# Per-buffer completion semaphores for the attention phase's running-sum chunk stores

A Trainium2 kernel in raw Bass, reviewed for correctness before it was run.

## The reference

~~~python
import numpy as np
import jax
import jax.numpy as jnp
def _softmax(x, axis=-1):
    return jax.nn.softmax(x, axis=axis)
def _gelu(x):
    return jax.nn.gelu(x, approximate=True)
def _silu(x):
    return jax.nn.silu(x)
def _sigmoid(x):
    return jax.nn.sigmoid(x)
def _layernorm(x, axis=-1, eps=1e-05):
    m = jnp.mean(x, axis=axis, keepdims=True)
    v = jnp.var(x, axis=axis, keepdims=True)
    return (x - m) / jnp.sqrt(v + eps)
def _scatter_add(tgt, idx, src, axis=0):
    return tgt.at[idx].add(src)
def _segment_sum(src, seg, n):
    return jax.ops.segment_sum(src, seg, n)
kernel_name = 'mk_gnn_ffn_d1_gnn_r8_df4d04'
def setup_inputs(seed: int=0):
    np.random.seed(seed)
    _w = jnp.asarray
    def _rec_inputs():
        import jax
        import jax.numpy as jnp
        _gk = jax.random.key(seed)
        x = -0.0003713 + 1 * jax.random.normal(jax.random.fold_in(_gk, 1), (12500, 256), jnp.float32)
        src = jax.random.randint(jax.random.fold_in(_gk, 2), (200000,), 0, 12500, jnp.int32)
        dst = jax.random.randint(jax.random.fold_in(_gk, 3), (200000,), 0, 12500, jnp.int32)
        _o = jnp.argsort(dst, stable=True)
        src = src[_o]
        dst = dst[_o]
        return (x, src, dst)
    x, src, dst = _rec_inputs()
    def _L0_gnn_setup():
        import jax, jax.numpy as jnp
        import numpy as np
        N, E = (6250, 100000)
        IN_C, HID_C, OUT_C = (256, 256, 256)
        def _gcn_prep(edge_index, n_nodes):
            src = jnp.concatenate([edge_index[0], jnp.arange(n_nodes, dtype=edge_index.dtype)])
            dst = jnp.concatenate([edge_index[1], jnp.arange(n_nodes, dtype=edge_index.dtype)])
            deg = jax.ops.segment_sum(jnp.ones_like(dst, dtype=jnp.float32), dst, num_segments=n_nodes)
            deg_inv_sqrt = jnp.where(deg > 0, jax.lax.rsqrt(jnp.maximum(deg, 1.0)), 0.0)
            norm = deg_inv_sqrt[src] * deg_inv_sqrt[dst]
            return (src, dst, norm)
        def _gcn_layer(x, src, dst, norm, W, b, n_nodes):
            h = x @ W
            msg = h[src] * norm[:, None]
            out = jax.ops.segment_sum(msg, dst, num_segments=n_nodes)
            return out + b
        key = jax.random.key(seed)
        ks = jax.random.split(key, 8)
        x_piece = jax.random.normal(ks[0], (N, IN_C), dtype=jnp.float32)
        edge_index_piece = jax.random.randint(ks[1], (2, E), 0, N, dtype=jnp.int64)
        batch = jnp.zeros((N,), dtype=jnp.int64)
        def glorot(k, fan_in, fan_out):
            s = jnp.sqrt(6.0 / (fan_in + fan_out)).astype(jnp.float32)
            return jax.random.uniform(k, (fan_in, fan_out), jnp.float32, -s, s)
        return {'x_piece': x_piece, 'edge_index_piece': edge_index_piece, 'batch': batch, 'W1': glorot(ks[2], IN_C, HID_C), 'b1': jnp.zeros((HID_C,), jnp.float32), 'W2': glorot(ks[3], HID_C, HID_C), 'b2': jnp.zeros((HID_C,), jnp.float32), 'W3': glorot(ks[4], HID_C, OUT_C), 'b3': jnp.zeros((OUT_C,), jnp.float32)}
    _L0_gnn_all = _L0_gnn_setup()
    _L0_gnn_in = {k: v for k, v in _L0_gnn_all.items() if k in ('W1', 'b1', 'W2', 'b2', 'W3', 'b3')}
    del _L0_gnn_all
    def _L0_ffn_setup():
        import jax, jax.numpy as jnp
        import numpy as np
        B, N, D = (16, 512, 256)
        NUM_EXPERTS, TOP_K, HEADS = (4, 2, 4)
        N_EDGES = 131072
        LN_EPS = 1e-05
        def _layernorm(x, g, b):
            mu = x.mean(-1, keepdims=True)
            var = ((x - mu) ** 2).mean(-1, keepdims=True)
            return (x - mu) * jax.lax.rsqrt(var + LN_EPS) * g + b
        def _forward(x, edge_index, W_gat, att_src, att_dst, b_gat, ln_gamma, ln_beta, W1, b1, W2, b2):
            Bc, Nc, Dc = x.shape
            M = Bc * Nc
            x_flat = x.reshape(M, Dc)
            h = (x_flat @ W_gat).reshape(M, HEADS, NUM_EXPERTS)
            loops = jnp.arange(M, dtype=edge_index.dtype)
            src = jnp.concatenate([edge_index[0], loops])
            dst = jnp.concatenate([edge_index[1], loops])
            a_src = (h * att_src).sum(-1)
            a_dst = (h * att_dst).sum(-1)
            e = jax.nn.leaky_relu(a_src[src] + a_dst[dst], negative_slope=0.2)
            e_max = jax.ops.segment_max(e, dst, num_segments=M)
            ee = jnp.exp(e - e_max[dst])
            denom = jax.ops.segment_sum(ee, dst, num_segments=M)
            alpha = ee / (denom[dst] + 1e-16)
            msg = h[src] * alpha[:, :, None]
            agg = jax.ops.segment_sum(msg, dst, num_segments=M).reshape(M, HEADS * NUM_EXPERTS) + b_gat
            scores = _layernorm(agg, ln_gamma, ln_beta).reshape(M, HEADS, NUM_EXPERTS).mean(1)
            scores = scores.reshape(Bc, Nc, NUM_EXPERTS)
            topk_s, topk_i = jax.lax.top_k(scores, TOP_K)
            w = jax.nn.softmax(topk_s, axis=-1)
            out = jnp.zeros_like(x)
            for ei in range(NUM_EXPERTS):
                g = jnp.where(topk_i == ei, w, 0.0).sum(-1)
                hh = jax.nn.gelu(x @ W1[ei] + b1[ei], approximate=False)
                out = out + g[..., None] * (hh @ W2[ei] + b2[ei])
            return out
        key = jax.random.key(seed)
        ks = jax.random.split(key, 8)
        s = 0.05
        return {'x': jax.random.normal(ks[0], (B, N, D), jnp.float32), 'W_gat': jax.random.normal(ks[1], (D, HEADS * NUM_EXPERTS), jnp.float32) * s, 'att_src': jax.random.normal(ks[2], (HEADS, NUM_EXPERTS), jnp.float32) * s, 'att_dst': jax.random.normal(ks[3], (HEADS, NUM_EXPERTS), jnp.float32) * s, 'b_gat': jnp.zeros((HEADS * NUM_EXPERTS,), jnp.float32), 'ln_gamma': jnp.ones((HEADS * NUM_EXPERTS,), jnp.float32), 'ln_beta': jnp.zeros((HEADS * NUM_EXPERTS,), jnp.float32), 'W1': jax.random.normal(ks[4], (NUM_EXPERTS, D, 2 * D), jnp.float32) * s, 'b1': jnp.zeros((NUM_EXPERTS, 2 * D), jnp.float32), 'W2': jax.random.normal(ks[5], (NUM_EXPERTS, 2 * D, D), jnp.float32) * s, 'b2': jnp.zeros((NUM_EXPERTS, D), jnp.float32), 'edge_index': jax.random.randint(ks[6], (2, N_EDGES), 0, B * N, jnp.int32)}
    _L0_ffn_all = _L0_ffn_setup()
    _L0_ffn_in = {k: v for k, v in _L0_ffn_all.items() if k in ('W_gat', 'att_src', 'att_dst', 'b_gat', 'ln_gamma', 'ln_beta', 'W1', 'b1', 'W2', 'b2', 'edge_index')}
    del _L0_ffn_all
    return {'x': x, 'src': src, 'dst': dst, 'L0_gnn_W1': _L0_gnn_in['W1'], 'L0_gnn_b1': _L0_gnn_in['b1'], 'L0_gnn_W2': _L0_gnn_in['W2'], 'L0_gnn_b2': _L0_gnn_in['b2'], 'L0_gnn_W3': _L0_gnn_in['W3'], 'L0_gnn_b3': _L0_gnn_in['b3'], 'L0_ffn_W_gat': _L0_ffn_in['W_gat'], 'L0_ffn_att_src': _L0_ffn_in['att_src'], 'L0_ffn_att_dst': _L0_ffn_in['att_dst'], 'L0_ffn_b_gat': _L0_ffn_in['b_gat'], 'L0_ffn_ln_gamma': _L0_ffn_in['ln_gamma'], 'L0_ffn_ln_beta': _L0_ffn_in['ln_beta'], 'L0_ffn_W1': _L0_ffn_in['W1'], 'L0_ffn_b1': _L0_ffn_in['b1'], 'L0_ffn_W2': _L0_ffn_in['W2'], 'L0_ffn_b2': _L0_ffn_in['b2'], 'L0_ffn_edge_index': _L0_ffn_in['edge_index']}
def reference(x, src, dst, L0_gnn_W1, L0_gnn_b1, L0_gnn_W2, L0_gnn_b2, L0_gnn_W3, L0_gnn_b3, L0_ffn_W_gat, L0_ffn_att_src, L0_ffn_att_dst, L0_ffn_b_gat, L0_ffn_ln_gamma, L0_ffn_ln_beta, L0_ffn_W1, L0_ffn_b1, L0_ffn_W2, L0_ffn_b2, L0_ffn_edge_index):
    import jax
    import jax.numpy as jnp
    def _L0_gnn_ref(x_piece, edge_index_piece, batch, W1, b1, W2, b2, W3, b3):
        import jax, jax.numpy as jnp
        import numpy as np
        N, E = (6250, 100000)
        IN_C, HID_C, OUT_C = (256, 256, 256)
        def _gcn_prep(edge_index, n_nodes):
            src = jnp.concatenate([edge_index[0], jnp.arange(n_nodes, dtype=edge_index.dtype)])
            dst = jnp.concatenate([edge_index[1], jnp.arange(n_nodes, dtype=edge_index.dtype)])
            deg = jax.ops.segment_sum(jnp.ones_like(dst, dtype=jnp.float32), dst, num_segments=n_nodes)
            deg_inv_sqrt = jnp.where(deg > 0, jax.lax.rsqrt(jnp.maximum(deg, 1.0)), 0.0)
            norm = deg_inv_sqrt[src] * deg_inv_sqrt[dst]
            return (src, dst, norm)
        def _gcn_layer(x, src, dst, norm, W, b, n_nodes):
            h = x @ W
            msg = h[src] * norm[:, None]
            out = jax.ops.segment_sum(msg, dst, num_segments=n_nodes)
            return out + b
        n_nodes = x_piece.shape[0]
        src, dst, norm = _gcn_prep(edge_index_piece, n_nodes)
        x = _gcn_layer(x_piece, src, dst, norm, W1, b1, n_nodes)
        x = jax.nn.gelu(x)
        x = _gcn_layer(x, src, dst, norm, W2, b2, n_nodes)
        x = jax.nn.gelu(x)
        x = _gcn_layer(x, src, dst, norm, W3, b3, n_nodes)
        return x
    def _L0_ffn_ref(x, W_gat, att_src, att_dst, b_gat, ln_gamma, ln_beta, W1, b1, W2, b2, edge_index):
        import jax, jax.numpy as jnp
        import numpy as np
        B, N, D = (16, 512, 256)
        NUM_EXPERTS, TOP_K, HEADS = (4, 2, 4)
        N_EDGES = 131072
        LN_EPS = 1e-05
        def _layernorm(x, g, b):
            mu = x.mean(-1, keepdims=True)
            var = ((x - mu) ** 2).mean(-1, keepdims=True)
            return (x - mu) * jax.lax.rsqrt(var + LN_EPS) * g + b
        def _forward(x, edge_index, W_gat, att_src, att_dst, b_gat, ln_gamma, ln_beta, W1, b1, W2, b2):
            Bc, Nc, Dc = x.shape
            M = Bc * Nc
            x_flat = x.reshape(M, Dc)
            h = (x_flat @ W_gat).reshape(M, HEADS, NUM_EXPERTS)
            loops = jnp.arange(M, dtype=edge_index.dtype)
            src = jnp.concatenate([edge_index[0], loops])
            dst = jnp.concatenate([edge_index[1], loops])
            a_src = (h * att_src).sum(-1)
            a_dst = (h * att_dst).sum(-1)
            e = jax.nn.leaky_relu(a_src[src] + a_dst[dst], negative_slope=0.2)
            e_max = jax.ops.segment_max(e, dst, num_segments=M)
            ee = jnp.exp(e - e_max[dst])
            denom = jax.ops.segment_sum(ee, dst, num_segments=M)
            alpha = ee / (denom[dst] + 1e-16)
            msg = h[src] * alpha[:, :, None]
            agg = jax.ops.segment_sum(msg, dst, num_segments=M).reshape(M, HEADS * NUM_EXPERTS) + b_gat
            scores = _layernorm(agg, ln_gamma, ln_beta).reshape(M, HEADS, NUM_EXPERTS).mean(1)
            scores = scores.reshape(Bc, Nc, NUM_EXPERTS)
            topk_s, topk_i = jax.lax.top_k(scores, TOP_K)
            w = jax.nn.softmax(topk_s, axis=-1)
            out = jnp.zeros_like(x)
            for ei in range(NUM_EXPERTS):
                g = jnp.where(topk_i == ei, w, 0.0).sum(-1)
                hh = jax.nn.gelu(x @ W1[ei] + b1[ei], approximate=False)
                out = out + g[..., None] * (hh @ W2[ei] + b2[ei])
            return out
        return _forward(x, edge_index, W_gat, att_src, att_dst, b_gat, ln_gamma, ln_beta, W1, b1, W2, b2)
    edge_index = jnp.stack([src, dst])
    batch0 = jnp.zeros((12500,), jnp.int32)
    x = x + _L0_gnn_ref(_layernorm(x, axis=-1), edge_index, batch0, L0_gnn_W1, L0_gnn_b1, L0_gnn_W2, L0_gnn_b2, L0_gnn_W3, L0_gnn_b3)
    x = x + _L0_ffn_ref(_layernorm(x, axis=-1)[None], L0_ffn_W_gat, L0_ffn_att_src, L0_ffn_att_dst, L0_ffn_b_gat, L0_ffn_ln_gamma, L0_ffn_ln_beta, L0_ffn_W1, L0_ffn_b1, L0_ffn_W2, L0_ffn_b2, L0_ffn_edge_index)[0]
    return x
_drawn_inputs = setup_inputs
def setup_inputs(seed=0):
    import zlib
    import numpy as np
    out = dict(_drawn_inputs(seed))
    spreads = {'L0_gnn_b1': (0.0, 0.1),
     'L0_gnn_b2': (0.0, 0.1),
     'L0_gnn_b3': (0.0, 0.1),
     'L0_ffn_b_gat': (0.0, 0.1),
     'L0_ffn_ln_gamma': (1.0, 0.2),
     'L0_ffn_ln_beta': (0.0, 0.1),
     'L0_ffn_b1': (0.0, 0.1),
     'L0_ffn_b2': (0.0, 0.1)}
    factors = {}
    for name, (base, spread) in spreads.items():
        noise = np.random.default_rng([zlib.crc32(name.encode()), seed]).standard_normal(out[name].shape)
        drawn = base * np.exp(spread * noise) if base else spread * noise
        out[name] = jnp.asarray(drawn.astype(out[name].dtype))
    for name, factor in factors.items():
        out[name] = (out[name] * factor).astype(out[name].dtype)
    return out
~~~

## The kernel before

This version failed with a semaphore race:

~~~text
SemaphoreRace: Activation (I-14297) waits for semaphore $110 chunk_out >= 16, which can be met by Activation (I-13999) (incremented it to 16) and also by Activation (I-14149) (incremented it to 32): on hardware the wait may pass after either.
~~~

Parts that the change does not touch are left out, as marked.

~~~python
from contextlib import ExitStack
import concourse.bass as bass
from concourse import mybir
ALU = mybir.AluOpType
ACT = mybir.ActivationFunctionType
F32 = mybir.dt.float32
BF16 = mybir.dt.bfloat16
I32 = mybir.dt.int32
AX = mybir.AxisListType
P = 128
U = 16
SRC_BITS = 14
NO_DST = 255
BIG = -3.0e38
KEY_BASE = 1 << 30
EPS = 1e-5
def steps_for(edges, blocks):
    unit = P
    need = -(-edges // P) + blocks - 1
    return -(-need // unit) * unit
class Chain:
    def __init__(self, eng, sem):
# ... lines 23 to 27 left out
def build(nc, x, src, dst, gnn_w, gnn_b, w_gat, att_src, att_dst, b_gat, ln_gamma, ln_beta,
          ew1, eb1, ew2, eb2, edges2, out):
    N, D = x.shape
    NB = -(-N // P)
    TAIL = N - (NB - 1) * P
    KD = D // P
    NE, _, HID = ew1.shape
    KH = HID // P
    HE = w_gat.shape[1]
    NH = HE // NE
    GW = HE + 2 * NH
    RW = HE + 2 * NH
    CH = HE + NH
# ... lines 41 to 43 left out
    PAIRS = NB // 2
    EXT = 32
    assert E2 == P * COLS2 and COLS2 == 1024
    assert NB % 2 == 0 and N < 1 << SRC_BITS
    table = nc.dram_tensor("feature_table", (NB * P, D), F32).ap()
    gat_table = nc.dram_tensor("attention_table", (NB * P, GW), F32).ap()
    x1_dram = nc.dram_tensor("x_after_gnn", (NB * P, D), F32).ap()
    xnt_dram = nc.dram_tensor("x_normed_t", (NB, P, KD * P), F32).ap()
    list_dram = nc.dram_tensor("edge_list", (P * S1, 1), I32).ap()
    blk_dram = nc.dram_tensor("step_block", (S1,), I32).ap()
    first_dram = nc.dram_tensor("target_scores_at_first_edges", (E2 + NB * P, NH), F32).ap()
    run_dram = nc.dram_tensor("running_sums_of_edges", (E2 + P, RW), F32).ap()
    y_dram = nc.dram_tensor("expert_rows", (NB * P, NE, D), F32).ap()
    with ExitStack() as ctx:
        def sb(name, shape, dt=F32):
            return ctx.enter_context(nc.sbuf_tensor(name, shape, dt))
        phase_sems = []
        def sem(name):
            s = nc.alloc_semaphore(name=name)
            phase_sems.append(s)
            return s
        def end_phase():
            with nc.Block() as block:
                @block.gpsimd
                def _(pool):
                    for s in phase_sems:
                        pool.sem_clear(s)
            for s in phase_sems:
                nc.release_semaphore(s)
            phase_sems.clear()
        ps = ctx.enter_context(nc.psum_tensor("ps", [P, 8, 512], F32))
# ... lines 75 to 95 left out
        HG = sb("HG", [P, NB, GW])
# ... lines 97 to 111 left out
        s_held = ctx.enter_context(nc.semaphore("held"))
# ... lines 113 to 137 left out
        with nc.Block() as block:
            @block.gpsimd
            def _(pool):
                nc.gpsimd.iota(iota[:], pattern=[[1, P]], base=0, channel_multiplier=0,
                               allow_small_or_imprecise_dtypes=True)
# ... lines 143 to 150 left out
                nc.gpsimd.memset(lower[:], 1.0).then_inc(s_iota, 1)
                pool.wait_ge(s_iota, 1)
                nc.gpsimd.affine_select(out=ident[:], in_=ident[:], compare_op=ALU.not_equal, fill=1.0,
                                        base=0, pattern=[[-1, P]], channel_multiplier=1)
# ... lines 155 to 167 left out
        unsorted_i = sb("unsorted_flag", [P, 1], I32)
        def scatter_records(pool, rows, flat, records, target, s_stg, s_half, g0, g1):
            def half(g, h):
                nc.gpsimd.tensor_copy(stage[0:rows, h], flat[0:rows, bass.ds(g * (2 * U) + h * U, U)])
# ... lines 172 to 178 left out
            for h in range(2):
                half(g0, h)
                pool.wait_ge(s_stg, g0 * 2 + h + 1)
                scatter(h)
            with pool.Fori(g0 + 1, g1) as g:
                for h in range(2):
                    hold(pool, s_half[h], g * (16 * U))
                    half(g, h)
                    hold(pool, s_stg, g * 2 + (h + 1))
                    scatter(h)
            for h in range(2):
                pool.wait_ge(s_half[h], g1 * 16 * U)
        iota_rep = work[:, 0:P * U // 2].bitcast(BF16).rearrange("p (m u) -> p m u", u=U)
        hot_bf = onehot[:].rearrange("p a u m -> p (a u m)").bitcast(BF16).rearrange("p (a x) -> p a x", a=4)
# ... lines 193 to 218 left out
        def order_second():
# ... lines 220 to 224 left out
            C = COLS2
# ... lines 226 to 234 left out
            HALVES = C // U
# ... lines 236 to 239 left out
            with nc.Block() as block:
# ... lines 241 to 247 left out
                @block.gpsimd
                def _(pool):
                    nc.gpsimd.iota(dump, pattern=[[P, NB]], base=E2, channel_multiplier=1,
                                   allow_small_or_imprecise_dtypes=True)
# ... lines 252 to 407 left out
        def group(src_ap, dst_ap, rows, cols, S):
            i = 0
            E = rows * cols
# ... lines 411 to 424 left out
            TC = -(-E // P)
            TJ = -(-TC // P)
# ... lines 427 to 437 left out
            HALVES = cols // U
# ... lines 439 to 515 left out
            end_phase()
            s_run = sem("running_counts" + n)
            (s_cnt, s_pre, s_d, s_flat, s_padm, s_pad, s_stg, s_tick, s_list) = (
                sem(c + n) for c in ("counted", "prefix_done", "dve_chain", "places_done", "pads_made", "pads_stored",
                                     "scatter_staged", "pool_tick", "list_in"))
            s_half = [sem(f"scattered{h}" + n) for h in range(2)]
            flat = dst_i
            def general(eng, run):
                flag = eng.value_load(unsorted_i[0:1, 0:1], min_val=0, max_val=1)
                with eng.If(flag > 0):
                    run()
            with nc.Block() as block:
                @block.sync
                def _(sp):
                    def run():
                        sp.wait_ge(s_padm, 1)
                        sp.dma_start(list_dram.rearrange("(p s) a -> p (s a)", p=P), pads).then_inc(s_pad, 16)
                        for h in range(2):
                            sp.wait_ge(s_half[h], 16 * U * (HALVES // 2))
                        sp.dma_start(listed, list_dram.rearrange("(p s) a -> p (s a)", p=P)).then_inc(s_list, 16)
                    general(sp, run)
                @block.vector
                def _(dve):
                    def run():
                        link = Chain(dve, s_d)
                        nc.vector.memset(pads, NO_DST << SRC_BITS).then_inc(s_padm, 1)
# ... lines 542 to 545 left out
                        with dve.Fori(0, NB // 2) as g:
                            for a in range(2):
                                nc.vector.tensor_scalar(hot[a][0:rows], blk_f[0:rows],
                                                        iota[0:rows, bass.ds(g * 2 + a, 1)], None,
                                                        ALU.is_equal).then_inc(s_run, 1)
                            for a in range(2):
                                dve.wait_ge(s_run, a + 1)
                                nc.vector.tensor_tensor_scan(cum[a][0:rows], hot[a][0:rows], hot[a][0:rows],
                                                             base[0:rows, bass.ds(g * 2 + a, 1)],
                                                             ALU.add, ALU.bypass).then_inc(s_run, 1)
                            for a in range(2):
                                dve.wait_ge(s_run, a * 2 + 3)
                                nc.vector.copy_predicated(pos[0:rows], hot[a][0:rows].bitcast(mybir.dt.uint16),
                                                          cum[a][0:rows]).then_inc(s_run, 1)
                            dve.wait_ge(s_run, 6)
                            dve.sem_clear(s_run)
                        link(nc.vector.tensor_copy(dst_i[0:rows], pos[0:rows]))
                        link(nc.vector.tensor_scalar(blk_i[0:rows], dst_i[0:rows], 7, None, ALU.logical_shift_right))
# ... lines 564 to 573 left out
                        link(nc.vector.tensor_copy(dloc[i][:, 0:S], pads))
                    general(dve, run)
                @block.tensor
                def _(pe):
                    def run():
                        pe.wait_ge(s_cnt, NB + 2)
                        nc.tensor.matmul(ps[:, 0, NB:2 * NB], lower[0:rows], cnt[0:rows], start=True,
                                         stop=True).then_inc(s_pre, 1)
                    general(pe, run)
                @block.gpsimd
                def _(pool):
                    def run():
                        pool.wait_ge(s_flat, 1)
                        pool.wait_ge(s_pad, 16)
                        scatter_records(pool, rows, flat, src_i, list_dram, s_stg, s_half, 0, HALVES // 2)
                    general(pool, run)
            end_phase()
            s_laid, s_m, s_r, s_f, s_tp, s_tc = (sem(c) for c in ("laid_out", "raw_cleared", "raw_in", "raw_floats", "turned", "turned_copied"))
# ... lines 592 to 594 left out
            assert tail > 0 and TJ * P <= 4 * 512
            def sorted_case(eng, run):
                flag = eng.value_load(unsorted_i[0:1, 0:1], min_val=0, max_val=1)
                with eng.If(flag < 1):
                    run()
            with nc.Block() as block:
                @block.sync
                def _(sp):
                    def run():
                        sp.wait_ge(s_m, 1)
                        for a, v in enumerate((src_ap, dst_ap)):
# ... lines 606 to 609 left out
                            sp.dma_start(raw[a][rest:rest + 1, full:full + tail],
                                         v[(full + rest) * P:E].rearrange("(t p) -> t p", t=1)).then_inc(s_r, 16)
                    sorted_case(sp, run)
                @block.vector
                def _(dve):
                    def run():
                        nc.vector.memset(raw[0][:, full:full + P], 0)
                        nc.vector.memset(raw[1][:, full:full + P], 1 << 20).then_inc(s_m, 1)
# ... lines 618 to 625 left out
                        with dve.Fori(0, NB) as b:
# ... lines 627 to 629 left out
                            with dve.Fori(q0, q1, EXT) as s:
# ... lines 631 to 635 left out
                                dve.sem_clear(s_laid)
                    sorted_case(dve, run)
                @block.tensor
                def _(pe):
                    def run():
                        pe.wait_ge(s_f, 1)
                        for a in range(2):
# ... lines 643 to 645 left out
                        mm.then_inc(s_tp, 1)
                    sorted_case(pe, run)
            end_phase()
        rows1 = 125
        order_second()
        group(src, dst, rows1, E1 // rows1, S1)
        CHUNKS = 7
        PER = NB // CHUNKS
# ... lines 654 to 706 left out
        HV = S1 // U
        LAPS = HV // 4
        Q = 4
        QH = U // Q
# ... lines 711 to 719 left out
        def aggregate(l):
# ... lines 721 to 729 left out
            with nc.Block() as block:
# ... lines 731 to 740 left out
                @block.gpsimd
                def _(pool):
                    def gather(m, r):
                        pool.wait_ge(s_stg, m + 1)
                        pool.sem_inc(s_tick, 1)
                        pool.wait_ge(s_used, m + 1)
                        pool.sem_inc(s_tick, 1)
                        for k in range(U):
                            nc.gpsimd.indirect_dma_start(
                                out=ring[:, r % 2, k], out_offset=None, in_=table,
                                in_offset=bass.IndirectOffsetOnAxis(ap=stage4[r][:, k:k + 1], axis=0),
                            ).then_inc(s_row[r % 2][k // Q], 16)
                    halves(pool, gather)
                @block.tensor
                def _(pe):
# ... lines 756 to 981 left out
            @block.sync
            def _(sp):
                for r in range(2):
                    sp.sem_inc(s_xo[r], 16)
                def store(n, r):
                    hold(sp, s_xt, n + 3)
                    sp.dma_start(xnt_dram[bass.ds(n * 2, 2)].rearrange("a p f -> p a f"), zt[:, r]).then_inc(s_xo[r], 16)
                skewed(sp, PAIRS, (0, store))
                for r in range(2):
                    sp.wait_ge(s_xo[r], 16 * ((PAIRS + 1 - r) // 2 + 1))
                sp.wait_ge(s_g, 1)
                sp.dma_start(gat_table.rearrange("(b p) f -> p b f", p=P), HG[:]).then_inc(s_go, 16)
                sp.wait_ge(s_go, 16)
        end_phase()
        CC = P
        NC = COLS2 // CC
        at = [0]
        def area(*shape):
            n = 1
            for d in shape:
                n *= d
            a = acc[:, at[0]:at[0] + n]
            at[0] += n
            names = "abcd"[:len(shape)]
            return a.rearrange(f"p ({' '.join(names)}) -> p {' '.join(names)}", **dict(zip(names[1:], shape[1:])))
        rows = area(2, CC, GW)
        run = area(2, CC, RW)
        ade = area(NH, COLS2)
        z, e, top = area(NH, CC), area(NH, CC), area(NH, CC + 1)
        pw = area(2, NH, CC)
        xs = area(HE, CC)
        yst = area(4, 2, D)
        tails = area(3, CH)
        ends_m, ends_s = area(P + 1), area(P + 1)
        ends_e, ends_x, ends_t = area(2, P), area(P), area(P)
        fix, fixed = area(RW), area(RW)
        fix_m, fix_e = area(NH), area(2, NH)
        fix_t = area(2, CH)
        assert at[0] <= NB * D
        node_rows = rows.rearrange("p a b c -> p (a b c)")[:, 0:NB * RW].rearrange("p (b f) -> p b f", f=RW)
        first_rows = run.rearrange("p a b c -> p (a b c)")[:, 0:COLS2 * NH].rearrange("p (c f) -> p c f", f=NH)
        first_lead = fix
        w1 = onehot[:].rearrange("p a u m -> p (a u m)").rearrange("p (e k n) -> p e k n", e=NE, k=KD)
        w2 = work[:, 0:NE * KH * D].rearrange("p (e k n) -> p e k n", e=NE, k=KH)
        o = NE * KH * D
        b2 = work[:, o:o + NE * D].rearrange("p (e n) -> p e n", e=NE)
        o += NE * D
        xt = work[:, o:o + 2 * 2 * D].rearrange("p (r a k n) -> p r a k n", r=2, a=2, k=KD)
        o += 2 * 2 * D
        hid = work[:, o:o + 2 * KH * 2 * P].rearrange("p (r k n) -> p r k n", r=2, k=KH)
        assert o + 2 * KH * 2 * P <= 2 * U * D
        b1 = eb1_sb[:].rearrange("p (e k) -> p e k", e=NE)
        s_put, s_lead = sem("first_scores_put"), sem("lead_rows_in")
        s_rows = [sem(f"edge_rows_in{r}") for r in range(2)]
        s_took, s_first, s_ade = sem("edge_rows_used"), sem("first_scores_in"), sem("target_scores_spread")
        s_sc, s_exp, s_run, s_out = sem("scores"), sem("exps"), sem("chunk_done"), sem("chunk_out")
        s_top, s_fixrow, s_fixput, s_node = sem("tops_copied"), sem("fix_rows_in"), sem("fix_rows_out"), sem("node_rows_in")
        s_tail, s_tailt, s_ende, s_endt, s_fixd, s_fixe, s_fixo = (sem(c) for c in (
            "tails_ready", "tails_turned", "ends_scores", "ends_exps", "ends_turned", "fix_scores", "fix_exps"))
        s_end2, s_fixed = sem("ends_to_turn"), sem("fix_done")
        s_c = sem("edge_chain")
        s_ew = sem("expert_weights")
        s_xt = [sem(f"xn_t_in{r}") for r in range(2)]
        s_yo = [sem(f"y_out{r}") for r in range(4)]
        s_up, s_gl, s_dn, s_yc = (sem(c) for c in ("up_done", "gelu_done", "down_done", "expert_stored"))
        FIRST, PER_CHUNK = 4, 6
        def schedule(pair, chunk):
            for g in range(FIRST):
                pair(g)
            done = FIRST
            for i in range(NC):
                for g in range(done, min(done + PER_CHUNK, PAIRS)):
                    pair(g)
                done = min(done + PER_CHUNK, PAIRS)
                chunk(i)
            assert done == PAIRS
        with nc.Block() as block:
            @block.gpsimd
            def _(pool):
                for b in range(NB):
                    nc.gpsimd.indirect_dma_start(
                        out=first_dram, out_offset=bass.IndirectOffsetOnAxis(ap=put_at[:, b:b + 1], axis=0),
                        in_=HG[:, b, CH:GW], in_offset=None).then_inc(s_put, 16)
                nc.gpsimd.indirect_dma_start(
                    out=first_lead, out_offset=None, in_=gat_table,
                    in_offset=bass.IndirectOffsetOnAxis(ap=lead[:, 0:1], axis=0)).then_inc(s_lead, 16)
                for i in range(NC):
                    if i >= 2:
                        pool.wait_ge(s_took, i - 1)
                    for c in range(CC):
                        nc.gpsimd.indirect_dma_start(
                            out=rows[:, i % 2, c], out_offset=None, in_=gat_table,
                            in_offset=bass.IndirectOffsetOnAxis(ap=idx[1][:, i * CC + c:i * CC + c + 1], axis=0),
                        ).then_inc(s_rows[i % 2], 16)
                pool.wait_ge(s_out, 16 * NC)
                nc.gpsimd.indirect_dma_start(
                    out=fix, out_offset=None, in_=run_dram,
                    in_offset=bass.IndirectOffsetOnAxis(ap=lead[:, 1:2], axis=0)).then_inc(s_fixrow, 16)
                pool.wait_ge(s_fixed, 1)
                nc.gpsimd.indirect_dma_start(
                    out=run_dram, out_offset=bass.IndirectOffsetOnAxis(ap=lead[:, 2:3], axis=0),
                    in_=fixed, in_offset=None).then_inc(s_fixput, 16)
                pool.wait_ge(s_fixput, 16)
                for b in range(NB):
                    nc.gpsimd.indirect_dma_start(
                        out=node_rows[:, b], out_offset=None, in_=run_dram,
                        in_offset=bass.IndirectOffsetOnAxis(ap=take_at[:, b:b + 1], axis=0)).then_inc(s_node, 16)
                pool.wait_ge(s_node, 16 * NB)
            @block.sync
            def _(sp):
                sp.dma_start(w1, ew1.rearrange("e (k p) n -> p e k n", p=P)).then_inc(s_ew, 16)
                sp.dma_start(w2, ew2.rearrange("e (k p) n -> p e k n", p=P)).then_inc(s_ew, 16)
                sp.dma_start(b1, eb1.rearrange("e (k p) -> p e k", p=P), allow_slow_non_contiguous=True).then_inc(s_ew, 16)
                sp.dma_start(b2.rearrange("p e n -> p (e n)"), eb2.rearrange("(a e) n -> a (e n)", a=1).broadcast_to([P, NE * D])).then_inc(s_ew, 16)
                def load(g):
                    sp.dma_start(xt[:, g % 2].rearrange("p a k n -> p a (k n)"),
                                 xnt_dram[g * 2:g * 2 + 2].rearrange("a p f -> p a f")).then_inc(s_xt[g % 2], 16)
                load(0)
                load(1)
                for g in range(PAIRS):
                    for x in range(NE):
                        if x == 0 and g >= 1 and g + 1 < PAIRS:
                            sp.wait_ge(s_up, g * NE)
                            load(g + 1)
                        sp.wait_ge(s_yc, g * NE + x + 3)
                        sp.dma_start(y_dram[g * 2 * P:(g * 2 + 2) * P, x].rearrange("(a p) f -> p a f", p=P),
                                     yst[:, x]).then_inc(s_yo[x], 16)
                for x in range(NE):
                    sp.wait_ge(s_yo[x], 16 * PAIRS)
            @block.tensor
            def _(pe):
                pe.wait_ge(s_ew, 64)
                def down(g, x):
                    pe.wait_ge(s_gl, g * NE + (x + 3))
                    pe.wait_ge(s_yc, g * NE + (x + 1))
                    for a in range(2):
                        to = ps[:, 4 + x % 2, a * D:(a + 1) * D]
                        for m in range(KH):
                            mm = nc.tensor.matmul(to, hid[:, x % 2, m, a * P:(a + 1) * P], w2[:, x, m],
                                                  start=(m == 0), stop=(m == KH - 1), skip_group_check=True)
                    mm.then_inc(s_dn, 1)
                def body(g, r, uses):
                    pe.wait_ge(s_xt[r], uses * 16)
                    for x in range(NE):
                        pe.wait_ge(s_gl, g * NE + (x + 1))
                        for m in range(KH):
                            for k in range(KD):
                                mm = nc.tensor.matmul(
                                    ps[:, 2 * (x % 2) + m // 2, (m % 2) * 2 * P:(m % 2 + 1) * 2 * P],
                                    w1[:, x, k, m * P:(m + 1) * P], xt[:, r, :, k],
                                    start=(k == 0), stop=(k == KD - 1), skip_group_check=True)
                        mm.then_inc(s_up, 1)
                        if x > 0:
                            down(g, x - 1)
                    down(g, NE - 1)
                with pe.Fori(0, (PAIRS - 1) // 2) as q:
                    for r in range(2):
                        body(q * 2 + r, r, q + 1)
                body(PAIRS - 1, 0, (PAIRS - 1) // 2 + 1)
                pe.wait_ge(s_tail, 1)
                for j in range(3):
                    mm = nc.tensor.transpose(ps[0:CH, 6, j * P:(j + 1) * P], tails[:, j], ident[:])
                mm.then_inc(s_tailt, 1)
                pe.wait_ge(s_end2, 1)
                nc.tensor.transpose(ps[:, 7, 0:CH], ends_s[0:CH, 0:P], ident[0:CH, 0:CH])
                nc.tensor.transpose(ps[:, 7, CH:2 * CH], ends_m[0:CH, 0:P], ident[0:CH, 0:CH]).then_inc(s_fixd, 1)
            @block.scalar
            def _(act):
                act.wait_ge(s_ew, 64)
                act.sem_inc(s_gl, 2)
                def pair(g):
                    if g == FIRST + 1:
                        act.wait_ge(s_put, 16 * NB)
                        act.dma_start(first_rows, first_dram[0:E2].rearrange("(p c) f -> p c f", p=P)).then_inc(s_first, 16)
                    for x in range(NE):
                        act.wait_ge(s_up, g * NE + x + 1)
                        if g * NE + x >= 2:
                            act.wait_ge(s_dn, g * NE + x - 1)
                        for m in range(KH):
                            ge = nc.scalar.activation(hid[:, x % 2, m], ps[:, 2 * (x % 2) + m // 2, (m % 2) * 2 * P:(m % 2 + 1) * 2 * P],
                                                      ACT.Gelu, bias=b1[:, x, m:m + 1])
                        ge.then_inc(s_gl, 1)
                def chunk(i):
                    act.wait_ge(s_sc, i + 1)
                    nc.scalar.activation(pw[:], pw[:], ACT.Exp).then_inc(s_exp, 1)
                    if i >= 2:
                        act.wait_ge(s_out, 16 * (i - 1))
                    nc.scalar.copy(run[:, i % 2, :, CH:RW].rearrange("p c h -> p h c"), top[:, :, 1:CC + 1]).then_inc(s_top, 1)
                    act.wait_ge(s_run, i + 1)
                    act.wait_ge(s_top, i + 1)
                    act.dma_start(run_dram[0:E2].rearrange("(p c) f -> p c f", p=P)[:, i * CC:(i + 1) * CC],
                                  run[:, i % 2]).then_inc(s_out, 16)
                schedule(pair, chunk)
                act.wait_ge(s_ende, 1)
                nc.scalar.activation(ends_e[0:CH], ends_e[0:CH], ACT.Exp).then_inc(s_endt, 1)
                act.wait_ge(s_fixe, 1)
                nc.scalar.activation(fix_e, fix_e, ACT.Exp).then_inc(s_fixo, 1)
                act.wait_ge(s_out, 16 * NC)
            @block.vector
            def _(dve):
                link = Chain(dve, s_c)
                dve.wait_ge(s_ew, 64)
                dve.sem_inc(s_yc, 2)
                def pair(g):
                    for x in range(NE):
                        n = g * NE + x
                        dve.wait_ge(s_dn, n + 1)
                        if g >= 1:
                            dve.wait_ge(s_yo[x], 16 * g)
                        nc.vector.tensor_tensor(yst[:, x], ps[:, 4 + x % 2].rearrange("p (a f) -> p a f", a=2),
                                                b2[:, x].unsqueeze(1).broadcast_to([P, 2, D]), ALU.add).then_inc(s_yc, 1)
                def spread():
                    dve.wait_ge(s_first, 16)
                    dve.wait_ge(s_lead, 16)
                    link(nc.vector.tensor_copy(first_rows[:, 0], first_lead[:, CH:GW]))
                    for j in range(NH):
                        ins = nc.vector.tensor_tensor_scan(ade[:, j], carry2[:], first_rows[:, :, j], 0.0, ALU.mult, ALU.add)
                    link(ins)
                def chunk(i):
                    h = rows[:, i % 2]
                    cols = slice(i * CC, (i + 1) * CC)
                    if i == 0:
                        spread()
                        link(nc.vector.memset(top[:, :, 0:1], 0.0))
                    else:
                        dve.wait_ge(s_top, i)
                        link(nc.vector.tensor_copy(top[:, :, 0:1], top[:, :, CC:CC + 1]))
                    dve.wait_ge(s_rows[i % 2], 16 * CC * (i // 2 + 1))
                    link(nc.vector.tensor_tensor(z, h[:, :, HE:CH].rearrange("p c h -> p h c"), ade[:, :, cols], ALU.add))
                    link(nc.vector.scalar_tensor_tensor(e, z, 0.2, z, ALU.mult, ALU.max))
                    for j in range(NH):
                        ins = nc.vector.tensor_tensor_scan(top[:, j, 1:CC + 1], reset2[:, cols], e[:, j], top[:, j, 0:1],
                                                           ALU.add, ALU.max)
                    link(ins)
                    nc.vector.tensor_tensor(pw[:, 1], e, top[:, :, 1:CC + 1], ALU.subtract)
                    link(nc.vector.tensor_tensor(z, top[:, :, 0:CC], reset2[:, cols].unsqueeze(1).broadcast_to([P, NH, CC]), ALU.add))
                    nc.vector.tensor_tensor(pw[:, 0], z, top[:, :, 1:CC + 1], ALU.subtract).then_inc(s_sc, 1)
                    dve.wait_ge(s_exp, i + 1)
                    for j in range(NH):
                        ins = nc.vector.tensor_tensor(xs[:, j * NE:(j + 1) * NE], h[:, :, j * NE:(j + 1) * NE].rearrange("p c e -> p e c"),
                                                      pw[:, 1, j].unsqueeze(1).broadcast_to([P, NE, CC]), ALU.mult)
                    link(ins)
                    dve.sem_inc(s_took, 1)
                    if i >= 2:
                        dve.wait_ge(s_out, 16 * (i - 1))
                    before = run[:, (i + 1) % 2, CC - 1]
                    for f in range(CH):
                        j = f // NE if f < HE else f - HE
                        x = xs[:, f] if f < HE else pw[:, 1, j]
                        ins = nc.vector.tensor_tensor_scan(run[:, i % 2, :, f], pw[:, 0, j], x,
                                                           0.0 if i == 0 else before[:, f:f + 1], ALU.mult, ALU.add)
                    ins.then_inc(s_run, 1)
                    dve.wait_ge(s_run, i + 1)
                schedule(pair, chunk)
                tail = run[:, (NC - 1) % 2, CC - 1]
                dve.wait_ge(s_top, NC)
                nc.vector.tensor_copy(tails[:, 0], tail[:, 0:CH])
                nc.vector.tensor_copy(tails[:, 1, HE:CH], tail[:, CH:RW])
                nc.vector.tensor_copy(tails[:, 1, 0:HE].rearrange("p (h e) -> p h e", e=NE),
                                      tail[:, CH:RW].unsqueeze(2).broadcast_to([P, NH, NE]))
                link(nc.vector.tensor_scalar(tails[:, 2], ones[:, 0:CH], lead_f[:, 0:1], None, ALU.mult))
                nc.vector.memset(ends_m[0:CH, 0:1], 0.0)
                link(nc.vector.memset(ends_s[0:CH, 0:1], 0.0))
                dve.sem_inc(s_tail, 1)
                dve.wait_ge(s_tailt, 1)
                t_s, t_m, t_b = (ps[0:CH, 6, j * P:(j + 1) * P] for j in range(3))
                link(nc.vector.tensor_copy(ends_t[0:CH], t_b))
                link(nc.vector.tensor_tensor_scan(ends_m[0:CH, 1:P + 1], ends_t[0:CH], t_m, 0.0, ALU.add, ALU.max))
                nc.vector.tensor_tensor(ends_e[0:CH, 1], t_m, ends_m[0:CH, 1:P + 1], ALU.subtract)
                link(nc.vector.tensor_tensor(ends_x[0:CH], ends_m[0:CH, 0:P], ends_t[0:CH], ALU.add))
                link(nc.vector.tensor_tensor(ends_e[0:CH, 0], ends_x[0:CH], ends_m[0:CH, 1:P + 1], ALU.subtract))
                dve.sem_inc(s_ende, 1)
                dve.wait_ge(s_endt, 1)
                link(nc.vector.tensor_tensor(ends_x[0:CH], t_s, ends_e[0:CH, 1], ALU.mult))
                link(nc.vector.tensor_tensor_scan(ends_s[0:CH, 1:P + 1], ends_e[0:CH, 0], ends_x[0:CH], 0.0, ALU.mult, ALU.add))
                dve.sem_inc(s_end2, 1)
                dve.wait_ge(s_fixd, 1)
                dve.wait_ge(s_fixrow, 16)
                c_s, c_m = ps[:, 7, 0:CH], ps[:, 7, CH + HE:2 * CH]
                link(nc.vector.tensor_tensor(fix_m, fix[:, CH:RW], c_m, ALU.max))
                nc.vector.tensor_tensor(fix_e[:, 0], fix[:, CH:RW], fix_m, ALU.subtract)
                link(nc.vector.tensor_tensor(fix_e[:, 1], c_m, fix_m, ALU.subtract))
                dve.sem_inc(s_fixe, 1)
                nc.vector.tensor_copy(fixed[:, CH:RW], fix_m)
                dve.wait_ge(s_fixo, 1)
                for w, v in enumerate((fix[:, 0:CH], c_s)):
                    nc.vector.tensor_tensor(fix_t[:, w, 0:HE].rearrange("p (h e) -> p h e", e=NE),
                                            v[:, 0:HE].rearrange("p (h e) -> p h e", e=NE),
                                            fix_e[:, w].unsqueeze(2).broadcast_to([P, NH, NE]), ALU.mult)
                    link(nc.vector.tensor_tensor(fix_t[:, w, HE:CH], v[:, HE:CH], fix_e[:, w], ALU.mult))
                link(nc.vector.tensor_tensor(fixed[:, 0:CH], fix_t[:, 0], fix_t[:, 1], ALU.add))
                dve.sem_inc(s_fixed, 1)
        end_phase()
        small = run.rearrange("p a b c -> p (a b c)")[:, 0:3 * NB * HE].rearrange("p (a b e) -> p a b e", a=3, b=NB)
        sums = ade.rearrange("p a b -> p (a b)")[:, 0:NB * CH].rearrange("p (b f) -> p b f", f=CH)
        both = xs.rearrange("p a b -> p (a b)")[:, 0:2 * NB * NH].rearrange("p (w b h) -> p w b h", w=2, b=NB)
        tops = yst.rearrange("p a b c -> p (a b c)")[:, 0:NB * NH].rearrange("p (b h) -> p b h", h=NH)
        own = yst.rearrange("p a b c -> p (a b c)")[:, NB * NH:2 * NB * NH].rearrange("p (b h) -> p b h", h=NH)
        s_eo, s_e, s_ee = sem("node_chain"), sem("node_scores"), sem("node_exps")
        with nc.Block() as block:
# ... lines 1282 to 1360 left out
        SLOTS = 4
# ... lines 1362 to 1364 left out
        s_x1 = [sem(f"x1_in{r}") for r in range(SLOTS)]
        s_step, s_out = sem("expert_added"), sem("rows_out")
        STEPS = 2 * NE
        with nc.Block() as block:
            @block.sync
            def _(sp):
# ... lines 1371 to 1376 left out
                for g in range(PAIRS):
                    r = g % SLOTS
                    sp.wait_ge(s_step, STEPS * (g + 1))
                    if g < PAIRS - 1:
                        sp.dma_start(out[g * 2 * P:(g * 2 + 2) * P].rearrange("(a p) f -> p a f", p=P),
                                     ring_x[:, r]).then_inc(s_out, 16)
                    else:
                        sp.dma_start(out[g * 2 * P:g * 2 * P + P], ring_x[:, r, 0]).then_inc(s_out, 16)
                        sp.dma_start(out[g * 2 * P + P:N], ring_x[0:TAIL, r, 1]).then_inc(s_out, 16)
                    if g >= 1 and g + SLOTS - 1 < PAIRS:
                        sp.wait_ge(s_out, 16 * g)
                        load(g + SLOTS - 1)
                sp.wait_ge(s_out, 16 * (PAIRS + 1))
            @block.vector
            def _(dve):
# ... lines 1392 to 1404 left out
INS = ["x", "src", "dst", "L0_gnn_W1", "L0_gnn_b1", "L0_gnn_W2", "L0_gnn_b2", "L0_gnn_W3", "L0_gnn_b3",
       "L0_ffn_W_gat", "L0_ffn_att_src", "L0_ffn_att_dst", "L0_ffn_b_gat", "L0_ffn_ln_gamma", "L0_ffn_ln_beta",
       "L0_ffn_W1", "L0_ffn_b1", "L0_ffn_W2", "L0_ffn_b2", "L0_ffn_edge_index"]
def kernel(**inputs):
# ... lines 1409 to 1413 left out
    for name in INS:
        v = np.ascontiguousarray(inputs[name])
        arrays[name + "_in"] = v
        a[name] = nc.dram_tensor(name + "_in", v.shape, mybir.dt.from_np(v.dtype), kind="ExternalInput").ap()
    out = nc.dram_tensor("out", inputs["x"].shape, F32, kind="ExternalOutput").ap()
# ... lines 1419 to 1425 left out
~~~

## The change

The edge phase builds running softmax sums in eight chunks. It double-buffers them in `run` and stores each chunk to `run_dram` from the Activation queue. The single semaphore that counted these stores becomes a pair, one per buffer half. A chunk that reuses a half now waits only for the store that last read that half, and the final waits require the full count on both semaphores.

~~~diff
--- before.py
+++ after.py
@@ -1033,9 +1033,10 @@
         b1 = eb1_sb[:].rearrange("p (e k) -> p e k", e=NE)
         s_put, s_lead = sem("first_scores_put"), sem("lead_rows_in")
         s_rows = [sem(f"edge_rows_in{r}") for r in range(2)]
         s_took, s_first, s_ade = sem("edge_rows_used"), sem("first_scores_in"), sem("target_scores_spread")
-        s_sc, s_exp, s_run, s_out = sem("scores"), sem("exps"), sem("chunk_done"), sem("chunk_out")
+        s_sc, s_exp, s_run = sem("scores"), sem("exps"), sem("chunk_done")
+        s_out = [sem(f"chunk_out{r}") for r in range(2)]
         s_top, s_fixrow, s_fixput, s_node = sem("tops_copied"), sem("fix_rows_in"), sem("fix_rows_out"), sem("node_rows_in")
         s_tail, s_tailt, s_ende, s_endt, s_fixd, s_fixe, s_fixo = (sem(c) for c in (
             "tails_ready", "tails_turned", "ends_scores", "ends_exps", "ends_turned", "fix_scores", "fix_exps"))
         s_end2, s_fixed = sem("ends_to_turn"), sem("fix_done")
@@ -1072,9 +1073,10 @@
                         nc.gpsimd.indirect_dma_start(
                             out=rows[:, i % 2, c], out_offset=None, in_=gat_table,
                             in_offset=bass.IndirectOffsetOnAxis(ap=idx[1][:, i * CC + c:i * CC + c + 1], axis=0),
                         ).then_inc(s_rows[i % 2], 16)
-                pool.wait_ge(s_out, 16 * NC)
+                for r in range(2):
+                    pool.wait_ge(s_out[r], 16 * NC // 2)
                 nc.gpsimd.indirect_dma_start(
                     out=fix, out_offset=None, in_=run_dram,
                     in_offset=bass.IndirectOffsetOnAxis(ap=lead[:, 1:2], axis=0)).then_inc(s_fixrow, 16)
                 pool.wait_ge(s_fixed, 1)
@@ -1164,20 +1166,21 @@
                 def chunk(i):
                     act.wait_ge(s_sc, i + 1)
                     nc.scalar.activation(pw[:], pw[:], ACT.Exp).then_inc(s_exp, 1)
                     if i >= 2:
-                        act.wait_ge(s_out, 16 * (i - 1))
+                        act.wait_ge(s_out[i % 2], 16 * (i // 2))
                     nc.scalar.copy(run[:, i % 2, :, CH:RW].rearrange("p c h -> p h c"), top[:, :, 1:CC + 1]).then_inc(s_top, 1)
                     act.wait_ge(s_run, i + 1)
                     act.wait_ge(s_top, i + 1)
                     act.dma_start(run_dram[0:E2].rearrange("(p c) f -> p c f", p=P)[:, i * CC:(i + 1) * CC],
-                                  run[:, i % 2]).then_inc(s_out, 16)
+                                  run[:, i % 2]).then_inc(s_out[i % 2], 16)
                 schedule(pair, chunk)
                 act.wait_ge(s_ende, 1)
                 nc.scalar.activation(ends_e[0:CH], ends_e[0:CH], ACT.Exp).then_inc(s_endt, 1)
                 act.wait_ge(s_fixe, 1)
                 nc.scalar.activation(fix_e, fix_e, ACT.Exp).then_inc(s_fixo, 1)
-                act.wait_ge(s_out, 16 * NC)
+                for r in range(2):
+                    act.wait_ge(s_out[r], 16 * NC // 2)
             @block.vector
             def _(dve):
                 link = Chain(dve, s_c)
                 dve.wait_ge(s_ew, 64)
@@ -1222,9 +1225,9 @@
                                                       pw[:, 1, j].unsqueeze(1).broadcast_to([P, NE, CC]), ALU.mult)
                     link(ins)
                     dve.sem_inc(s_took, 1)
                     if i >= 2:
-                        dve.wait_ge(s_out, 16 * (i - 1))
+                        dve.wait_ge(s_out[i % 2], 16 * (i // 2))
                     before = run[:, (i + 1) % 2, CC - 1]
                     for f in range(CH):
                         j = f // NE if f < HE else f - HE
                         x = xs[:, f] if f < HE else pw[:, 1, j]
~~~

## The check

The check is the build for the chip, then a run in the instruction-level simulator with its race detector on. The run must end, and the outputs must be finite and agree with the reference within bounds. The ways it can end:

A. it passes
B. a data race: two accesses to the same memory (SBUF, PSUM or DRAM) that nothing orders, a PSUM bank conflict among them
C. a semaphore race: a wait that different increments can meet, or an increment or clear that is not ordered with a wait and can change what the wait sees
D. deadlock or hang: instructions wait on each other for ever, whether the build finds the cycle, the simulator stops, or the run times out
E. NaN or inf turns up in an output or on the way
F. wrong values: finite, but they differ from the reference by more than the check allows
G. a read of memory that was never written or still holds another tile's data, or an access out of bounds
H. the build refuses the kernel: no space, an operand or instruction that the hardware rules do not allow, or a check of the builder such as low-precision accumulation
I. the chip stops the program with an error

## The review, before the run

**Changed counts.** `COLS2 = 1024` and `CC = 128`, so `NC = 8`. Each parity gets four stores and ends at 64, and `16 * NC // 2` is 64. The waits in Pool and at the end of Activation match this.

**Reuse waits.** For chunks 2 and 3, `16 * (i // 2)` is 16, for 4 and 5 it is 32, and for 6 and 7 it is 48. Before chunk i exactly `i // 2` stores of that parity have been issued. Store i is issued after Activation's own wait, and also after `act.wait_ge(s_run, i + 1)`. That increment follows DVE's wait on the same semaphore. No second store of one parity is ever in flight beside a pending wait, so the reported race is closed for both waiting engines.

**Buffers in this phase.**
- `run`: ACT writes columns `CH:RW`, DVE writes `0:CH`, and the store waits for `s_run` and `s_top`. Safe.
- `before` reads only columns below `CH` of the other half, and those are DVE's own writes. Safe.
- `first_rows` aliases `run`. `spread()` finishes before `s_sc` reaches 1, and ACT's first copy waits for that. Safe.
- `fix` aliases `first_lead`. Pool refills it after both store counts, which follow `spread()` through `s_run`. Safe.
- `rows`: the gather for chunk i waits for `s_took >= i - 1`, and DVE waits for all 128 gathers of a chunk. Safe.
- `xt`: `load(g + 1)` waits for `s_up >= g * NE`, so the previous load of that parity was already consumed. Safe.
- `yst`: there is one `s_yo[x]` per slot, and each store follows the wait on its predecessor. Safe.
- Banks 6 and 7 are handed over by `s_tailt` and `s_fixd`. Each DVE instruction shown there takes at most one PSUM tensor. Safe.
- Both new semaphores come from `sem()`, so `end_phase` clears and releases them. The later `s_out` rebinds the name to a single semaphore and does not index the list.

**Least trusted place: the output loop of the last phase.** It counts every store on one `s_out` ("rows_out"). After issuing store g it runs `sp.wait_ge(s_out, 16 * g)` and then `load(g + SLOTS - 1)`.

Take g = 1. Stores 0 and 1 have both been issued from SP, each adding 16, and the wait asks for 16. `load(4)` then overwrites slot 0, which store 0 reads. The intended meaning is "store 0 has landed", but store 1 alone can supply the same count.

Only `sp.wait_ge(s_step, STEPS * (g + 1))` stands between the two stores. It orders store 1 after DVE's work, not after store 0's completion. The Trainium skill's page "DMA: Bandwidth & Descriptors" says completion is not FIFO per issuing engine. It also says that two DMAs in flight on one semaphore can satisfy a wait meant for the earlier one.

This has the shape of the reported failure: two stores from one queue, one semaphore, and a wait for 16 that either can meet. The pattern repeats for later g, since `PAIRS = 49` and the guard `g + SLOTS - 1 < PAIRS` holds up to g = 45. The change does not touch it. The loads beside it already use one semaphore per slot (`s_x1`), but the stores do not.

One doubt remains. Store 1 is issued just before the wait, so store 0 may meet it first in simulated time. A detector that looks only at increments already made could miss the race. One that orders increments against waits should still report it.

**Remaining risk.** The fix-up stage and the hidden node phase run after the earlier stop. Indices in `lead` and `take_at` could reach rows of `run_dram` that were never written, but nothing visible shows that. The changed lines alter no arithmetic.

Chances: A 0.14, B 0.06, C 0.69, D 0.02, E 0.02, F 0.03, G 0.03, H 0.01, I 0.00.

Forecast: C

## The result

The version failed with a semaphore race.

~~~text
SemaphoreRace: SP (I-16290) waits for semaphore $153 rows_out >= 16, which can be met by SP (I-16286) (incremented it to 16) and also by SP (I-16288) (incremented it to 32): on hardware the wait may pass after either.
~~~

## The repair

A later version passed the same check. Against the failing version:

~~~diff
--- before.py
+++ after.py
@@ -238,19 +238,20 @@
                                         "counts_copied", "prefix", "to_turn", "turned", "zeros_put",
                                         "ends_ready", "ends_shifted", "first_rows_cleared"))
             with nc.Block() as block:
                 @block.sync
                 def _(sp):
                     sp.dma_start(dst_i, edges2[1].rearrange("(p c) -> p c", p=P)).then_inc(s_in, 16)
                     sp.dma_start(src_i, edges2[0].rearrange("(p c) -> p c", p=P)).then_inc(s_in, 16)
                     sp.dma_start(first_dram[0:E2].rearrange("(p a b) f -> p a (b f)", p=P, a=32),
                                  zeros[:].unsqueeze(1).broadcast_to([P, 32, P])).then_inc(s_z, 16)
-                    sp.wait_ge(s_z, 16)
+                    sp.dma_start(run_dram[E2:E2 + P], zeros[:, 0:RW]).then_inc(s_z, 16)
+                    sp.wait_ge(s_z, 32)
                 @block.gpsimd
                 def _(pool):
                     nc.gpsimd.iota(dump, pattern=[[P, NB]], base=E2, channel_multiplier=1,
                                    allow_small_or_imprecise_dtypes=True)
                     nc.gpsimd.iota(column, pattern=[[1, C]], base=0, channel_multiplier=0,
                                    allow_small_or_imprecise_dtypes=True).then_inc(s_dump, 1)
                 @block.vector
                 def _(dve):
                     link = Chain(dve, s_d)
@@ -1360,42 +1361,44 @@
                 nc.scalar.activation(rstd[:], mv[:, :, 0], ACT.Sqrt, bias=eps[:, 0:1], scale=1.0 / HE).then_inc(s_rs, 1)
                 act.wait_ge(s_rv, 2)
                 nc.scalar.activation(gates[:], u16[:, :, 2 * NE:3 * NE], ACT.Exp).then_inc(s_re, 1)
         end_phase()
         SLOTS = 4
         ring_y = work[:].rearrange("p (s a e f) -> p s a e f", s=SLOTS, a=2, e=NE)
         ring_x = acc[:, 0:SLOTS * 2 * D].rearrange("p (s a f) -> p s a f", s=SLOTS, a=2)
         s_y = [sem(f"y_in{r}") for r in range(SLOTS)]
         s_x1 = [sem(f"x1_in{r}") for r in range(SLOTS)]
-        s_step, s_out = sem("expert_added"), sem("rows_out")
+        s_out = [sem(f"rows_out{r}") for r in range(SLOTS)]
+        s_step = sem("expert_added")
         STEPS = 2 * NE
         with nc.Block() as block:
             @block.sync
             def _(sp):
                 def load(g):
                     r = g % SLOTS
                     sp.dma_start(ring_y[:, r], y_dram[g * 2 * P:(g * 2 + 2) * P].rearrange("(a p) e f -> p a e f", p=P)).then_inc(s_y[r], 16)
                     sp.dma_start(ring_x[:, r], x1_dram[g * 2 * P:(g * 2 + 2) * P].rearrange("(a p) f -> p a f", p=P)).then_inc(s_x1[r], 16)
                 for g in range(SLOTS):
                     load(g)
                 for g in range(PAIRS):
                     r = g % SLOTS
                     sp.wait_ge(s_step, STEPS * (g + 1))
                     if g < PAIRS - 1:
                         sp.dma_start(out[g * 2 * P:(g * 2 + 2) * P].rearrange("(a p) f -> p a f", p=P),
-                                     ring_x[:, r]).then_inc(s_out, 16)
+                                     ring_x[:, r]).then_inc(s_out[r], 16)
                     else:
-                        sp.dma_start(out[g * 2 * P:g * 2 * P + P], ring_x[:, r, 0]).then_inc(s_out, 16)
-                        sp.dma_start(out[g * 2 * P + P:N], ring_x[0:TAIL, r, 1]).then_inc(s_out, 16)
+                        sp.dma_start(out[g * 2 * P:g * 2 * P + P], ring_x[:, r, 0]).then_inc(s_out[r], 16)
+                        sp.dma_start(out[g * 2 * P + P:N], ring_x[0:TAIL, r, 1]).then_inc(s_out[r], 16)
                     if g >= 1 and g + SLOTS - 1 < PAIRS:
-                        sp.wait_ge(s_out, 16 * g)
+                        sp.wait_ge(s_out[(g - 1) % SLOTS], 16 * ((g - 1) // SLOTS + 1))
                         load(g + SLOTS - 1)
-                sp.wait_ge(s_out, 16 * (PAIRS + 1))
+                for r in range(SLOTS):
+                    sp.wait_ge(s_out[r], 16 * ((PAIRS - 1 - r) // SLOTS + 1 + (r == (PAIRS - 1) % SLOTS)))
             @block.vector
             def _(dve):
                 n = 0
                 for g in range(PAIRS):
                     r = g % SLOTS
                     dve.wait_ge(s_y[r], 16 * (g // SLOTS + 1))
                     dve.wait_ge(s_x1[r], 16 * (g // SLOTS + 1))
                     for x in range(NE):
                         for a in range(2):
~~~

## Which parts matter

Each of these was run through the same check:

- only the part of the repair at lines 247 to 247 (from `sp.wait_ge(s_z, 16)`) of the failing version: failed with a semaphore race, as before
- the repair without its part at lines 247 to 247 (from `sp.wait_ge(s_z, 16)`) of the failing version: passed the check

## Why

The fault is in the output loop of the last phase, which the change did not touch. All stores of result rows count on one semaphore, `s_out`, named "rows_out". After issuing store g, SP runs `sp.wait_ge(s_out, 16 * g)` and then `load(g + SLOTS - 1)`.

With `SLOTS = 4`, load g + 3 goes into slot (g + 3) % 4, which is the slot of store g - 1. The wait is therefore meant to say that stores 0 to g - 1 have landed. By then store g has been issued too, and it adds 16 to the same semaphore.

The tool's message fits g = 1:

- Only g = 1 gives the value 16, because the guard is `g >= 1` and the wait is `16 * g`.
- At that point SP has issued exactly two stores, 0 and 1. These must be the two increments named, I-16286 (to 16) and I-16288 (to 32).
- Between the two stores stands only `sp.wait_ge(s_step, STEPS * (g + 1))`. It orders store 1 after DVE's additions, not after store 0's completion.

So the count 16 can come from store 0, or in part from store 1 while store 0 is still in flight. In the second case `load(4)`, which writes `ring_x[:, 0]`, is issued while store 0 may still be in flight. The same shape repeats up to g = 45, the last trip for which g + 3 < 49.

The changed lines did their own work. The earlier message named "chunk_out", and this one no longer does. The later version that passes keeps the two `chunk_out` semaphores as they are. The version fails because a later phase holds a second instance of the same pattern.

The repair gives each slot its own semaphore, `s_out = [sem(f"rows_out{r}") for r in range(SLOTS)]`. Stores increment `s_out[r]`, and the wait becomes `sp.wait_ge(s_out[(g - 1) % SLOTS], 16 * ((g - 1) // SLOTS + 1))`.

- At g = 1 it asks for 16 on slot 0, where only store 0 has been issued.
- At g = 5 it asks for 32 on slot 0. Stores 0 and 4 have been issued there, and store 0 was already waited for.
- At g = 45 it asks for 192 on slot 0, which is all twelve stores 0, 4, …, 44.

In each case the wait asks for every store issued on that slot, so nothing else can meet it.

The closing waits ask for 224 on slot 0 (13 trips, plus one because the last pair is stored in two pieces) and 192 on each other slot. That is 50 stores, the same total as `16 * (PAIRS + 1)`. This is a cure: the load now waits for exactly the store that reads its slot.

The part at line 247, which zeroes `run_dram[E2:E2 + P]` and waits for 32 on `s_z`, has nothing to do with this failure. With that part alone the semaphore race remained, and the repair without it passed. The runs do not show what it was added for, only that this check does not need it.

## On a chip

SP could pass the wait on engine completions of store 1, and `load(4)` could then be issued while store 0 is still in flight. This rests on the code and on the Trainium skill's "DMA: Bandwidth & Descriptors", which says that two DMAs in flight on one semaphore can satisfy a wait meant for the earlier one. How often it would happen is not shown, since store 0 can start a whole pair of additions earlier; no chip run is shown.

## The review in hindsight

The review was right in both letter and place. The deciding step was to carry on past the changed phase and count the output loop at g = 1: "Stores 0 and 1 have both been issued from SP, each adding 16, and the wait asks for 16." It also saw that `s_step` orders store 1 after DVE's work only, not after store 0.

The review left open that "A detector that looks only at increments already made could miss the race." The earlier failure did not settle this. There the second store, I-14149, stood 148 instruction ids before the wait, I-14297, with six pairs of Gelu work between, so both increments may already have been made. Here the second store, I-16288, stands two ids before the wait, I-16290, and the tool still named it.

Its remark about unwritten rows of `run_dram` fits the rows from `E2` on, which no chunk store writes and which the repair zeroes at line 247. The run without that part shows the check did not turn on it.

## What to carry to other kernels

When a semaphore race is repaired by splitting one DMA completion semaphore per buffer, search the whole kernel for the same pattern: several DMAs in flight on one semaphore and a wait for less than all that have been issued. For each such wait, count the increments that may have been issued by that point; if there are more than it asks for, a later transfer may stand in for an earlier one. Issue order on one engine does not help, and neither does a compute wait between the two transfers unless it itself follows from the first one's completion. In this kernel one semaphore per slot, with a wait for every transfer issued on that slot so far, removed the ambiguity; elsewhere, check also that no further transfer on the slot can be issued before the wait has passed, unless its issue itself follows from the completion of the transfers that the wait counts.
